# A change to a kernel

A Trainium2 kernel in raw Bass. Each change is traced through the code before it is run; then its result is given, and at the end why.

## The inputs

From the reference program:

~~~python
kernel_name = 'mk_xattn_ffn_d1_seqx_r8_02c0a2'
~~~

The reference program's inputs, by name, type and shape:

~~~text
x: float32 [4, 256, 128]
ctx_512: float32 [4, 64, 64]
L0_xattn_Wk: float32 [128, 128]
L0_xattn_bk: float32 [128]
L0_xattn_Wq: float32 [128, 128]
L0_xattn_bq: float32 [128]
L0_xattn_Wv: float32 [128, 128]
L0_xattn_bv: float32 [128]
L0_xattn_Wck: float32 [64, 128]
L0_xattn_bck: float32 [128]
L0_xattn_Wcq: float32 [128, 128]
L0_xattn_bcq: float32 [128]
L0_xattn_Wcv: float32 [64, 128]
L0_xattn_bcv: float32 [128]
L0_xattn_Wp: float32 [128, 128]
L0_xattn_bp: float32 [128]
L0_ffn_Wr: float32 [128, 32]
L0_ffn_br: float32 [32]
L0_ffn_Wg_s: float32 [128, 64]
L0_ffn_bg_s: float32 [64]
L0_ffn_Wu_s: float32 [128, 64]
L0_ffn_bu_s: float32 [64]
L0_ffn_Wd_s: float32 [64, 128]
L0_ffn_bd_s: float32 [128]
L0_ffn_Wg: float32 [32, 128, 64]
L0_ffn_bg: float32 [32, 64]
L0_ffn_Wu: float32 [32, 128, 64]
L0_ffn_bu: float32 [32, 64]
L0_ffn_Wd: float32 [32, 64, 128]
L0_ffn_bd: float32 [32, 128]
~~~

## The kernel

This version passes the check below. Parts that the changes do not touch are left out, as marked.

~~~python
from contextlib import ExitStack
import concourse.bass as bass
from concourse import mybir
F32 = mybir.dt.float32
F32R = mybir.dt.float32r
BF16 = mybir.dt.bfloat16
ACT = mybir.ActivationFunctionType
ALU = mybir.AluOpType
AX = mybir.AxisListType
P = 128
BATCH, SEQ, C = 4, 256, 128
CTX, CTX_C = 64, 64
HEADS, D = 16, 8
GROUP = 4
GROUPS = HEADS // GROUP
STEPS = BATCH * GROUPS
TOKENS = BATCH * SEQ
CTX_KEYS = BATCH * CTX
TILES = TOKENS // P
CHUNK = 512
CHUNKS = TOKENS // CHUNK
# ... lines 22 to 28 left out
EXPERTS, TOP, INNER = 32, 8, 64
SPREADS = 4
SPREAD_UNITS = 4
PAIRS = EXPERTS // 2
UNITS = PAIRS + 1
SHARED = PAIRS
# ... lines 35 to 40 stand in the diff
ORDER = ((1, BIAS_K), (0, BIAS_Q), (2, BIAS_CQ))
LEAD = 6
LAST = 4
WORK = ([(u, c) for c in range(CHUNKS) for u in range(LEAD)]
        + [(u, c) for u in range(LEAD, UNITS - LAST) for c in range(CHUNKS)]
        + [(u, c) for c in range(CHUNKS) for u in range(UNITS - LAST, UNITS)])
ITEMS = len(WORK)
assert WORK[-1][0] == SHARED
SLOTS = 6
ROUND_STEP = STEPS - SLOTS
LAST_USE = {u: max(n for n, e in enumerate(WORK) if e[0] == u) for u in range(UNITS)}
FIRST_USE = {u: min(n for n, e in enumerate(WORK) if e[0] == u) for u in range(UNITS)}
SPLIT_AT = {LAST_USE[u - SLOTS] + 4: u for u in range(SLOTS, UNITS)}
CHUNK_DONE = [max(n for n, e in enumerate(WORK) if e[1] == c) for c in range(CHUNKS)]
assert all(n < FIRST_USE[u] for n, u in SPLIT_AT.items()) and len(SPLIT_AT) == UNITS - SLOTS
B_NAT0, B_NATC, B_NAT1, B_ST, B_OUT, B_MISC = 0, 1, 2, 4, 6, 7
B_MAX = B_NAT1 + 1
B_GATE, B_UP, B_WIDE = 0, 2, 4
B_QKC, B_VALUE, B_BIAS, B_CK = 4, 7, 2, 3
B_CV = B_OUT
FIRST_BATCHES = 2
def build(nc, x, ctx, w, out):
    with ExitStack() as stack:
        def sb(name, shape, dt=F32, until=None):
            return (until or stack).enter_context(nc.sbuf_tensor(name, shape, dt))
        def sem(name):
            return stack.enter_context(nc.semaphore(name))
        psum = stack.enter_context(nc.psum_tensor("psum", [P, 8, CHUNK], F32))
# ... lines 69 to 72 left out
        fill = sb("fill", [P, CHUNK], BF16)
        minus_half = sb("minus_half", [P, TILES])
        head_mask = sb("head_mask", [P, GROUP])
        spread = sb("spread", [P, PAIRS, P], F32R)
# ... lines 77 to 96 left out
        stats = sb("stats", [P, TILES, 6])
# ... lines 98 to 101 left out
        x1 = sb("x1", [P, TILES, C])
        xT_hi = sb("xT_hi", [P, TOKENS], F32R)
        xT_lo = sb("xT_lo", [P, TOKENS], F32R)
        ctxT = sb("ctxT", [CTX_C, BATCH, 2, CTX])
        value = sb("value", [P, TILES, HEADS, D + 1])
        cvalue = sb("cvalue", [P, BATCH, HEADS // 2, 32 + D + 1])
        row_max = sb("row_max", [P, 2, 4, GROUP], F32R)
        probs = sb("probs", [P, 2, 4, CHUNK])
        o_sb = sb("o_sb", [P, 2, CHUNK])
        r_den = sb("r_den", [P, 16])
        o_norm = sb("o_norm", [P, 2, 4 * PART])
        y_nat = sb("y_nat", [P, 2, 2, C])
        yT_hi = sb("yT_hi", [P, SEQ], F32R)
        yT_lo = sb("yT_lo", [P, SEQ], F32R)
        x2_norm = sb("x2_norm", [P, 2, C])
# ... lines 117 to 122 stand in the diff
        r_top = sb("r_top", [P, 2])
        route = sb("route", [P, 2, 2, P])
        routeT = sb("routeT", [P, TOKENS], F32R)
        with ExitStack() as attention:
            queries = sb("queries", [P, 2, BATCH, 2, SEQ], F32R, until=attention)
# ... lines 128 to 132 left out
            ckey_blocks = sb("ckey_blocks", [P, GROUPS, BATCH, GROUP, CTX], F32R, until=attention)
            ckey_rows = sb("ckey_rows", [P, GROUPS, CTX_KEYS], F32R, until=attention)
            spread_f = sb("spread_f", [P, SPREAD_UNITS, P], until=attention)
        gate = sb("gate", [P, 3, CHUNK])
        gated = sb("gated", [P, 3, CHUNK])
        hid = sb("hid", [P, 3, CHUNK])
# ... lines 139 to 156 left out
        in_ffn = [sem(f"in_ffn{k}") for k in range(SLOTS)]
# ... lines 158 to 196 left out
        fill_set = sem("fill_set")
        have_neg_mean = sem("have_neg_mean")
        max_done = sem("max_done")
        normalized = sem("normalized")
# ... lines 201 to 203 left out
        x2_normed = sem("x2_normed")
        x2T_split = sem("x2T_split")
# ... lines 206 to 211 stand in the diff
        hid_lo_done = sem("hid_lo_done")
        last_hid = sem("last_hid")
# ... lines 214 to 225 left out
        exp_done = sem("exp_done")
        o_copied = sem("o_copied")
# ... lines 228 to 233 stand in the diff
        last_hi = sem("last_hi")
        ffnT_copied = sem("ffnT_copied")
# ... lines 236 to 255 left out
        m_wide = sem("m_wide")
# ... lines 257 to 262 left out
        def bank(n, cols=CHUNK):
            return psum[:, n, 0:cols]
# ... lines 265 to 267 left out
        TAIL = ("y_turn", "project", "x2_turn", "router")
        tail_at = {0: [("x_pair", FIRST_BATCHES)]}
        for b in range(FIRST_BATCHES, BATCH):
            tail_at[2 * b - 3] = [("keys_queries", b)]
# ... lines 272 to 301 stand in the diff
        def projected(b, n, half):
            if n == 0:
                return keys[:, half, tokens(b)]
            return queries[:, half, b, n - 1, :]
        def product_bank(b, n):
            if b < FIRST_BATCHES:
                return bank(B_QKC + n, SEQ)
            half = n % 2
            return psum[:, B_MISC, SEQ * half:SEQ * (half + 1)]
# ... lines 311 to 316 stand in the diff
            return hid_lo_done, VECTOR_LO.index(n) + 1
        def routed(n):
            return sum(u != SHARED for u, _ in WORK[:n])
        def rows_of(n):
            return slice(INNER if WORK[n][0] == SHARED else 0, P)
        HALF = CHUNK // 2
        HALVES = (slice(0, HALF), slice(HALF, CHUNK))
# ... lines 324 to 368 left out
        def load_unit(sp, u):
            slot = u % SLOTS
            if u >= SLOTS:
                sp.wait_ge(ffn_lo, u - SLOTS + 1)
            if u == SHARED:
                sp.dma_start(w_ffn[:, slot, 0, 0:INNER], w["Wg_s"]).then_inc(in_ffn[slot], 16)
                sp.dma_start(w_ffn[:, slot, 0, INNER:P], w["Wu_s"]).then_inc(in_ffn[slot], 16)
                sp.dma_start(w_ffn[INNER:P, slot, 2, :], w["Wd_s"]).then_inc(in_ffn[slot], 16)
                return
            for n, name in enumerate(("Wg", "Wu")):
                sp.dma_start(w_ffn[:, slot, n, :].rearrange("h (e i) -> h e i", e=2),
                             w[name][2 * u:2 * u + 2].rearrange("e h i -> h e i")).then_inc(in_ffn[slot], 16)
            sp.dma_start(w_ffn[:, slot, 2, :],
                         w["Wd"][2 * u:2 * u + 2].rearrange("e i h -> (e i) h")).then_inc(in_ffn[slot], 16)
        @block.sync
        def _(sp):
# ... lines 385 to 397 left out
            for n, name in enumerate(("bv", "bcv")):
                sp.dma_start(b_wide[:, n, :], row(w[name]).to_broadcast([P, C])).then_inc(in_wide, 16)
# ... lines 400 to 418 left out
            sp.dma_start(b_down[0:EXPERTS, :], w["bd"]).then_inc(in_down_bias, 16)
            sp.dma_start(b_down[EXPERTS:2 * EXPERTS, :], w["bd"]).then_inc(in_down_bias, 16)
            sp.dma_start(b_down[2 * EXPERTS:2 * EXPERTS + 1, :], row(w["bd_s"])).then_inc(in_down_bias, 16)
            sp.dma_start(b_wide[:, 2, :], row(w["bp"]).to_broadcast([P, C])).then_inc(in_bp, 16)
            sp.dma_start(b_r[:, :], row(w["br"]).to_broadcast([P, EXPERTS])).then_inc(in_router, 16)
# ... lines 424 to 434 left out
        def _(pool):
            chained = [0]
            def chain(ins):
                chained[0] += 1
                ins.then_inc(g_chain, 1)
                pool.wait_ge(g_chain, chained[0])
# ... lines 441 to 478 left out
            def expand_ctx(g):
                pool.wait_ge(placed_ck[g], 48)
                for j in range(GROUP):
                    blocks, rows, mine = ckey_block(g, j)
                    pool.tensor_tensor(blocks, rows, mine.unsqueeze(2).to_broadcast([ROWS, BATCH, CTX]),
                                       ALU.mult).then_inc(pool_ckey_blocks_set, 1)
# ... lines 485 to 488 left out
            def add_bp(b):
                for t in (2 * b, 2 * b + 1):
                    ins = pool.tensor_tensor(x_sb[:, t, :], x_sb[:, t, :], b_wide[:, 2, :], ALU.add)
# ... lines 492 to 505 left out
            def split_unit(u):
                k = u % SLOTS
                pool.wait_ge(ffn_rounded, u + 1)
                ins = pool.tensor_tensor(w_ffn_lo[:, k, :, :], w_ffn[:, k, :, :], w_ffn_hi[:, k, :, :].bitcast(F32),
                                         ALU.subtract).then_inc(ffn_lo, 1)
            def add_y(i):
                b, g = divmod(i, GROUPS)
                pool.wait_ge(normalized, i + 1)
                if g == 0 and b >= 2:
                    pool.wait_ge(t_y, b - 1)
                pool.tensor_tensor(y_nat[:, b % 2, :, PART * g:PART * (g + 1)],
                                   o_norm[:, i % 2, 0:2 * PART].rearrange("p (t c) -> p t c", t=2),
                                   o_norm[:, i % 2, 2 * PART:4 * PART].rearrange("p (t c) -> p t c", t=2),
                                   ALU.add).then_inc(y_added, 1)
            def tail(name, b):
                if name == "project":
                    pool.wait_ge(var2_ready, b + 1)
                    pool.tensor_tensor(rstd[:, 2 * b:2 * b + 2], var_eps[:, 2 * b:2 * b + 2], minus_half[:, 0:2],
                                       ALU.pow).then_inc(have_rstd, 1)
                    pool.wait_ge(x2_normed, 2 * b + 2)
            for i in range(STEPS):
# ... lines 527 to 536 left out
                for name, b in tail_at.get(i, ()):
                    tail(name, b)
                if i == 0:
# ... lines 540 to 542 left out
                    chain(pool.memset(route[:, :, :, :], 0.0))
                    pool.memset(route[:, :, :, 2 * EXPERTS:2 * EXPERTS + 1], 1.0).then_inc(zeroed, 1)
# ... lines 545 to 548 left out
                    add_bp(i // 2 - 1)
                if i < BATCH:
# ... lines 551 to 560 stand in the diff
                    pool.wait_ge(m_down, n - 2)
# ... lines 562 to 568 stand in the diff
                split_unit(u)
            lower_half(POOL_LO[-1])
        @block.scalar
        def _(act):
# ... lines 573 to 594 left out
            act.copy(ctxT[:, :, 1, :], psum[0:CTX_C, B_VALUE, 0:CTX_KEYS]
                     .rearrange("p (b k) -> p b k", b=BATCH)).then_inc(have_ctxT2, 1)
# ... lines 597 to 627 left out
            def shift(i):
                b, g = divmod(i, GROUPS)
                act.wait_ge(t_max, i + 1)
                act.copy(query_rows[SHIFT_ROW:ROWS, b % 2, g, :, :],
                         psum[0:GROUP, B_MAX, :].rearrange("p (s n) -> p s n", s=2)).then_inc(shift_placed, 1)
            def exps(i, parts):
                if i >= 2:
                    act.wait_ge(m_out, i - 1)
                for c in parts:
                    act.wait_ge(m_st, 4 * i + c + 1)
                    act.activation(probs[:, i % 2, c, :], bank(B_ST + c % 2), ACT.Exp,
                                   scale=SCALE).then_inc(exp_done, 1)
            def copy_out(i):
                act.wait_ge(m_out, i + 1)
                if i >= 2:
                    act.wait_ge(t_out, i - 1)
                act.copy(o_sb[:, i % 2, :], bank(B_OUT)).then_inc(o_copied, 1)
            def round_unit(u):
                k = u % SLOTS
                act.wait_ge(in_ffn[k], 48 * (u // SLOTS + 1))
                if u >= SLOTS:
                    act.wait_ge(m_down, LAST_USE[u - SLOTS] + 1)
                act.copy(w_ffn_hi[:, k, :, :], w_ffn[:, k, :, :]).then_inc(ffn_rounded, 1)
            def tail(name, b):
                if name == "x_pair":
                    act.wait_ge(t_x, b + 1)
                    copy_hi(xT_hi[:, CHUNK:TOKENS], bank(B_MISC), xT_rounded)
                if name == "keys_queries":
                    round_qkc(b, 0)
                    round_qkc(b, 1)
                if name == "cross_values":
                    act.wait_ge(m_v, b + 1)
                    round_qkc(b, 2)
                if name == "y_turn":
                    act.wait_ge(t_y, b + 1)
                    copy_hi(yT_hi[:, :], bank(B_MISC, SEQ), yT_rounded)
                if name == "x2_turn":
                    act.wait_ge(t_x2, b + 1)
                    copy_hi(xT_hi[:, tokens(b)], bank(B_MISC, SEQ), x2T_rounded)
                if name == "route_turn":
                    act.wait_ge(t_route, b + 1)
                    act.copy(routeT[:, tokens(b)], bank(B_MISC, SEQ)).then_inc(routeT_ready, 1)
            def tail_rest(name, b):
                if name == "router":
                    act.wait_ge(logits_ready, b + 1)
                    act.activation(exp_neg[:, :, :], logits[:, :, :], ACT.Exp, scale=-1.0).then_inc(exp_neg_ready, 1)
            def norm(t):
                act.activation(x1[:, t, :], x_sb[:, t, :], ACT.Identity, scale=rstd[:, t:t + 1],
                               bias=neg_mean[:, t:t + 1]).then_inc(x_normed, 1)
# ... lines 677 to 683 stand in the diff
                    for t in range(*NORM_GROUPS[2]):
                        norm(t)
                if i + 1 < STEPS:
                    shift(i + 1)
                exps(i, (1,))
                if i + 3 < STEPS:
# ... lines 690 to 697 left out
                if ROUND_STEP <= i < ROUND_STEP + SLOTS:
                    round_unit(i - ROUND_STEP)
                if i % 2 and 0 <= i // 2 - 3 < SPREADS:
                    k = i // 2 - 3
                    act.wait_ge(have_spread, k + 1)
                    act.copy(spread[:, SPREAD_UNITS * k:SPREAD_UNITS * (k + 1), :],
                             spread_f[:, :, :]).then_inc(spread_copied, 1)
                exps(i, (2, 3))
                for name, b in tail_at.get(i, ()):
                    tail(name, b)
                if i:
                    copy_out(i - 1)
                for name, b in tail_at.get(i, ()):
                    tail_rest(name, b)
# ... lines 712 to 724 stand in the diff
                    act.wait_ge(*keys_of(BATCH - 2 + k, g))
                    act.wait_ge(placed_q[k][g], 96)
            for g in range(GROUPS):
# ... lines 728 to 737 stand in the diff
                        else:
                            act.wait_ge(gated_done, routed(n - 2))
                    of = slice(0, INNER if u == SHARED else P)
# ... lines 741 to 746 stand in the diff
                    if n >= 4:
                        act.wait_ge(m_down, n - 3)
                    act.copy(hid_hi[rows_of(n - 1), (n - 1) % 3, :],
                             hid[rows_of(n - 1), (n - 1) % 3, :]).then_inc(hid_rounded, 1)
                left_over(n, "B")
                left_over(n, "C")
                if n in SPLIT_AT:
                    round_unit(SPLIT_AT[n])
                if n == CHUNK_DONE[0] + 3:
                    act.wait_ge(m_down, CHUNK_DONE[0] + 1)
                    act.copy(ffnT[:, :], bank(6)).then_inc(ffnT_copied, 1)
# ... lines 758 to 765 left out
            for part in HALVES:
                act.copy(ffnT[:, part], bank(7)[:, part]).then_inc(ffnT_copied, 1)
        @block.vector
        def _(dve):
            chained = [0]
            def chain(ins):
                chained[0] += 1
                ins.then_inc(v_chain, 1)
                dve.wait_ge(v_chain, chained[0])
            def norm_stats(src, tiles, done):
# ... lines 776 to 781 left out
                dve.tensor_scalar(var_eps[:, tiles], moments[:, tiles, 1], LN_EPS, None, ALU.add).then_inc(done, 1)
# ... lines 783 to 787 left out
            def norm(k):
                dve.wait_ge(have_rstd, k + 1)
                for t in range(*NORM_GROUPS[k]):
                    dve.tensor_scalar(x1[:, t, :], x_sb[:, t, :], moments[:, t, 0:1], rstd[:, t:t + 1],
                                      ALU.subtract, ALU.mult).then_inc(x_normed, 1)
            def expand(i):
# ... lines 794 to 797 left out
                for j in (0, 1):
                    blocks, rows, mine = key_block(i, j)
                    dve.tensor_scalar(blocks, rows, mine, None, ALU.mult).then_inc(v_blocks_set, 1)
            def expand_ctx(g):
                dve.wait_ge(placed_ck[g], 48)
                for j in (0, 1):
                    blocks, rows, mine = ckey_block(g, j)
                    dve.tensor_scalar(blocks, rows, mine, None, ALU.mult).then_inc(v_ckey_blocks_set, 1)
# ... lines 806 to 808 left out
            dve.memset(fill[:, :], 0.0).then_inc(fill_set, 1)
# ... lines 810 to 814 left out
            dve.tensor_tensor(head_mask[:, :], head_mask[:, :], ident[:, SHIFT_ROW:ROWS], ALU.add).then_inc(have_mask, 1)
# ... lines 816 to 822 left out
            def value_add(dst, src, which, done):
                dve.tensor_tensor(dst, src, which, ALU.add).then_inc(done, 1)
# ... lines 825 to 827 left out
            def split_qkc(b, n):
                bias = ORDER[n][1]
                dve.wait_ge(qkc_rounded, 3 * b + max(n, b >= FIRST_BATCHES) + 1)
                dve.scalar_tensor_tensor(out=projected(b, n, 1), in0=product_bank(b, n),
                                         scalar=bias_cols[:, bias:bias + 1],
                                         in1=projected(b, n, 0).bitcast(F32),
                                         op0=ALU.add, op1=ALU.subtract).then_inc(qkc_split, 1)
# ... lines 835 to 846 left out
            dve.tensor_copy(bias_cols[:, BIAS_Q:BIAS_ROWS],
                            bank(B_BIAS, 4)).then_inc(have_bias_cols, 1)
# ... lines 849 to 852 left out
            dve.scalar_tensor_tensor(out=ckeys[:, 1, :], in0=bank(B_CK, CTX_KEYS),
                                     scalar=bias_cols[:, BIAS_CK:BIAS_CK + 1], in1=ckeys[:, 0, :].bitcast(F32),
                                     op0=ALU.add, op1=ALU.subtract).then_inc(ck_split, 1)
# ... lines 856 to 873 left out
            def maxima(i, outputs=-1):
                to = row_max[:, i % 2, :, :]
# ... lines 876 to 888 left out
                for name, b in between_at.get(i - 2, ()):
                    long_part(name, b)
# ... lines 891 to 901 left out
                if outputs >= 0:
                    normalize(outputs)
# ... lines 904 to 910 stand in the diff
                    dve.wait_ge(y_added, i - 1)
                dve.tensor_tensor(o_norm[:, i % 2, :].rearrange("p (j d) -> p j d", d=D), turned[:, :, 0:D],
                                  r_den[:, :].unsqueeze(2).to_broadcast([P, 16, D]), ALU.mult)\
                   .then_inc(normalized, 1)
            def tail(name, b):
                mine = slice(2 * b, 2 * b + 2)
                if name == "x_pair":
                    dve.wait_ge(xT_rounded, b + 1)
                    lo_half(xT_lo[:, CHUNK:TOKENS], bank(B_MISC), xT_hi[:, CHUNK:TOKENS], xT_split)
                if name == "keys_queries":
                    split_qkc(b, 0)
                    split_qkc(b, 1)
                if name == "cross_values":
                    split_qkc(b, 2)
                    values(b)
                if name == "y_turn":
                    dve.wait_ge(yT_rounded, b + 1)
                    lo_half(yT_lo[:, :], bank(B_MISC, SEQ), yT_hi[:, :], yT_split)
                if name == "project":
                    dve.wait_ge(m_proj, b + 1)
                    dve.wait_ge(have_x_bp, b + 1)
                    dve.tensor_tensor(x1[:, mine, :], bank(B_MISC, SEQ).rearrange("p (t c) -> p t c", t=2),
                                      x_sb[:, mine, :], ALU.add).then_inc(x1_ready, 1)
                if name == "x2_turn":
                    dve.wait_ge(x2T_rounded, b + 1)
                    lo_half(xT_lo[:, tokens(b)], bank(B_MISC, SEQ), xT_hi[:, tokens(b)],
                            x2T_split)
                if name == "router":
                    dve.wait_ge(m_router, b + 1)
                    dve.tensor_tensor(logits[:, :, :], bank(B_MISC, 2 * EXPERTS).rearrange("p (t e) -> p t e", t=2),
                                      b_r[:, :].unsqueeze(1).to_broadcast([P, 2, EXPERTS]),
                                      ALU.add).then_inc(logits_ready, 1)
            def tail_rest(name, b):
                mine = slice(2 * b, 2 * b + 2)
# ... lines 945 to 959 stand in the diff
                    dve.wait_ge(have_rstd, len(NORM_GROUPS) + b + 1)
                    for t in range(2):
# ... lines 962 to 967 stand in the diff
                                             in1=affinity[:, :, :], op0=ALU.is_lt, op1=ALU.mult)
                    chain(dve.tensor_scalar(top_sum[:, :], top_sum[:, :], 1e-9, None, ALU.add))
                    chain(dve.reciprocal(r_top[:, :], top_sum[:, :]))
                    chain(dve.tensor_tensor(affinity[:, :, :], affinity[:, :, :],
                                            r_top[:, :].unsqueeze(2).to_broadcast([P, 2, EXPERTS]), ALU.mult))
                    if b >= 2:
                        dve.wait_ge(t_route, b - 1)
                    if b == 0:
                        dve.wait_ge(zeroed, 4)
                    to = route[:, b % 2, :, :]
                    chain(dve.tensor_copy(to[:, :, 0:EXPERTS].bitcast(F32R), affinity[:, :, :]))
                    dve.tensor_tensor(to[:, :, EXPERTS:2 * EXPERTS], affinity[:, :, :], to[:, :, 0:EXPERTS],
                                      ALU.subtract).then_inc(route_ready, 1)
            dve.wait_ge(t_ffn_bias, 1)
            dve.tensor_copy(bias_cols[:, 0:2 * UNITS],
                            psum[:, B_BIAS, GROUP:GROUP + 2 * UNITS]).then_inc(have_ffn_bias, 1)
# ... lines 984 to 991 left out
            dve.scalar_tensor_tensor(out=neg_mean[:, rest], in0=moments[:, rest, 0], scalar=-1.0, in1=rstd[:, rest],
                                     op0=ALU.mult, op1=ALU.mult).then_inc(have_neg_mean, 1)
# ... lines 994 to 998 left out
            for i in range(STEPS):
                if i + 3 < STEPS:
                    expand(i + 3)
# ... lines 1002 to 1014 stand in the diff
                    tail(name, b)
# ... lines 1016 to 1022 left out
            def residual(c, part, turned, done):
                first = (CHUNK * c + part.start) // P
                tiles = slice(first, first + (part.stop - part.start) // P)
                dve.wait_ge(t_ffn, done)
# ... lines 1027 to 1043 stand in the diff
                k, rows = n % 3, rows_of(n)
# ... lines 1045 to 1052 stand in the diff
                    dve.wait_ge(gate_done, n + 1)
# ... lines 1054 to 1061 stand in the diff
                    dve.wait_ge(hid_rounded, n - 2)
                    dve.wait_ge(*lo_done(n - 3))
                if u != SHARED:
                    dve.wait_ge(m_wide, routed(n + 1))
                    dve.wait_ge(gated_done, routed(n + 1))
                    dve.tensor_tensor(hid[:, n % 3, :], gated[:, n % 3, :], bank(B_WIDE + n % 2),
                                      ALU.mult).then_inc(hid_done, 1)
                else:
                    for h, part in enumerate((slice(0, CHUNK),) if n < LAST_ITEM else HALVES):
                        dve.wait_ge(gate_done, n + 1 + h)
                        dve.scalar_tensor_tensor(out=hid[INNER:P, n % 3, part],
                                                 in0=psum[INNER:P, B_GATE + n % 2, part],
                                                 scalar=bias_cols[INNER:P, BIAS_UP + u:BIAS_UP + u + 1],
                                                 in1=gate[INNER:P, n % 3, part], op0=ALU.add, op1=ALU.mult
                                                 ).then_inc(hid_done if n < LAST_ITEM else last_hid, 1)
                left_over(n, "C")
# ... lines 1078 to 1094 left out
        def _(pe):
            misc_read = []
            def take_misc(reader, count):
                if misc_read:
                    pe.wait_ge(*misc_read.pop())
                if reader:
                    misc_read.append((reader, count))
# ... lines 1102 to 1112 left out
            def project(b):
# ... lines 1114 to 1140 left out
            pe.wait_ge(fill_set, 1)
# ... lines 1142 to 1156 left out
            pe.transpose(bank(B_BIAS, 4), qkc_bias[:, :], ident[0:4, 0:4]).then_inc(t_bias, 1)
# ... lines 1158 to 1171 left out
            def natural(i, output=-1):
# ... lines 1173 to 1191 left out
                def tile_1():
# ... lines 1193 to 1195 left out
                    masked(bank(B_MAX), 1, 1).then_inc(m_nat, 1)
                masked(bank(B_NAT0), 0, 0).then_inc(m_nat, 1)
# ... lines 1198 to 1227 left out
            def scores(i, c):
# ... lines 1229 to 1233 left out
                to = B_ST + c % 2
# ... lines 1235 to 1249 left out
            def attend_self(i):
                b, g = divmod(i, GROUPS)
                if i:
                    pe.wait_ge(o_copied, i)
                else:
                    pe.wait_ge(have_cvalue, 2)
                pe.wait_ge(have_value, b + 1)
                pe.wait_ge(selected, 2 * i + 1)
                for j in range(GROUP):
                    pe.matmul(psum[32 * j:32 * j + D + 1, B_OUT, 0:SEQ], value[:, 2 * b, GROUP * g + j, :],
                              probs[:, i % 2, j // 2, SEQ * (j % 2):SEQ * (j % 2 + 1)], start=True, stop=False,
                              skip_group_check=True)
                pe.wait_ge(selected, 2 * i + 2)
                for j in range(GROUP):
                    pe.matmul(psum[32 * j:32 * j + D + 1, B_OUT, P:SEQ], value[:, 2 * b + 1, GROUP * g + j, :],
                              probs[:, i % 2, 2, P * j:P * (j + 1)], start=False, stop=True, skip_group_check=True)
            def attend_context(i):
                b, g = divmod(i, GROUPS)
                pe.wait_ge(exp_done, 4 * i + 4)
                for j in range(2):
                    ins = pe.matmul(psum[64 * j:64 * j + 32 + D + 1, B_OUT, SEQ:2 * SEQ],
                                    cvalue[:, b, 2 * g + j, :], probs[:, i % 2, 3, SEQ * j:SEQ * (j + 1)],
                                    start=False, stop=True, skip_group_check=True)
# ... lines 1273 to 1281 stand in the diff
                reader = {"x_pair": xT_split, "keys_queries": qkc_split, "cross_values": have_value, "y_turn": yT_split, "project": x1_ready,
                          "x2_turn": x2T_split, "router": logits_ready,
                          "route_turn": routeT_ready}[name]
                take_misc(reader, 3 * b + 2 if name == "keys_queries" else b + 1)
                if name == "x_pair":
                    pe.wait_ge(x_normed, TILES)
                    for k in range(2 * b, TILES):
                        ins = pe.transpose(psum[:, B_MISC, P * (k % 4):P * (k % 4 + 1)], x1[:, k, :], ident[:, :])
# ... lines 1290 to 1328 left out
            project(1)
            turn_max(0)
            natural(1)
            for i in range(STEPS):
# ... lines 1333 to 1338 left out
                if i + 1 < STEPS:
                    turn_max(i + 1)
                if i + 2 < STEPS:
                    natural(i + 2, i - 2)
                    scores(i, 2)
# ... lines 1344 to 1349 stand in the diff
                for name, b in tail_at.get(i, ()):
# ... lines 1351 to 1369 stand in the diff
                cols = slice(c * CHUNK, (c + 1) * CHUNK)
# ... lines 1371 to 1373 left out
                if n >= 2:
                    pe.wait_ge(gate_done, n - 1)
                    if WORK[n - 2][0] == SHARED:
# ... lines 1377 to 1382 stand in the diff
                    u, c = WORK[n]
                    k = u % SLOTS
                    cols = slice(c * CHUNK, (c + 1) * CHUNK)
                    if n < LAST_ITEM:
                        project_gate(n)
                    left_over(n, "A")
                    if u != SHARED:
                        if n >= 2:
                            pe.wait_ge(gated_done, routed(n - 1))
# ... lines 1392 to 1404 stand in the diff
                    m = n - 2
                    u, c = WORK[m]
                    k = u % SLOTS
                    cols = slice(c * CHUNK, (c + 1) * CHUNK)
                    y = bank(6 + c)
                    rows = rows_of(m)
# ... lines 1411 to 1416 stand in the diff
                        pe.wait_ge(*lo_done(m))
                        product3(y, w_ffn_hi[rows, k, 2, :], w_ffn_lo[rows, k, 2, :], hid_hi[rows, m % 3, :],
                                 hid_lo[rows, m % 3, :], start=False, stop=u == UNITS - 1).then_inc(m_down, 1)
                    else:
                        for h, part in enumerate(HALVES):
                            pe.wait_ge(last_lo, h + 1)
# ... lines 1423 to 1428 stand in the diff
            for h, part in enumerate(HALVES):
                turn_ffn(pe, part, bank(h), 2 + h)
# ... lines 1431 to 1451 left out
~~~

## The check

Each version is built for the chip and then run in the instruction-level simulator with its race detector on. The run must end, and the outputs must be finite and agree with the reference within bounds. A version can fail by a data race, a semaphore race, a deadlock, NaN or inf, wrong values, a read of memory that it has not written, or a refusal by the build. The simulator fills memory that was never written with NaN and refuses most reads of bytes that still belong to an earlier tile.

## Change 1, to the kernel above

~~~diff
--- before.py
+++ after.py
@@ -35,6 +35,7 @@
 SCALE = float(1.0 / D ** 0.5)
 LN_EPS = 1e-5
 MASKED = -1e30
+TINY = 1.37e-30
 BIAS_GATE, BIAS_UP = 0, UNITS
 BIAS_Q, BIAS_K, BIAS_CQ, BIAS_CK = range(2 * UNITS, 2 * UNITS + 4)
 BIAS_ROWS = 2 * UNITS + 4
@@ -117,6 +118,8 @@
         logits = sb("logits", [P, 2, EXPERTS])
         exp_neg = sb("exp_neg", [P, 2, EXPERTS])
         affinity = sb("affinity", [P, 2, EXPERTS])
+        r_logits = sb("r_logits", [P, 2, EXPERTS])
+        silu_table = sb("silu_table", [P, 1])
         top = sb("top", [P, 2, TOP])
         not_top = sb("not_top", [P, 2, EXPERTS])
         top_sum = sb("top_sum", [P, 2])
@@ -206,6 +209,7 @@
         w_r_split = sem("w_r_split")
         b_down_split = sem("b_down_split")
         logits_ready = sem("logits_ready")
+        logits_guarded = sem("logits_guarded")
         route_ready = sem("route_ready")
         gated_done = sem("gated_done")
         hid_done = sem("hid_done")
@@ -228,6 +232,7 @@
         yT_rounded = sem("yT_rounded")
         x2T_rounded = sem("x2T_rounded")
         exp_neg_ready = sem("exp_neg_ready")
+        silu_ready = sem("silu_ready")
         routeT_ready = sem("routeT_ready")
         gate_done = sem("gate_done")
         hid_rounded = sem("hid_rounded")
@@ -272,30 +277,41 @@
             tail_at[2 * b - 2] = [("cross_values", b)]
         late_at = {}
         between_at = {}
-        for b in range(BATCH - 1):
+        for b in range(BATCH - 2):
             for n, name in enumerate(TAIL):
                 tail_at.setdefault(4 * b + 6 + n, []).append((name, b))
             between_at[4 * b + 8] = [("norm", b)]
-            late_at[4 * b + 11] = [("route_turn", b)]
-        beside = {(0, "A"): ("attend", STEPS - 1),
-                  (0, "B"): ("turn_out", STEPS - 2),
-                  (1, "A"): ("x2_turn", BATCH - 2),
-                  (1, "B"): ("router", BATCH - 2),
-                  (1, "C"): ("turn_out", STEPS - 1),
-                  (2, "A"): ("y_turn", BATCH - 1),
-                  (2, "B"): ("project", BATCH - 1),
-                  (3, "A"): ("route_turn", BATCH - 2),
-                  (4, "A"): ("x2_turn", BATCH - 1),
-                  (4, "B"): ("router", BATCH - 1),
-                  (6, "A"): ("route_turn", BATCH - 1)}
-        v_beside = {(0, "B"): ("norm", BATCH - 2),
-                    (1, "C"): ("router", BATCH - 2),
-                    (2, "A"): ("weights", BATCH - 2),
-                    (2, "C"): ("project", BATCH - 1),
-                    (3, "B"): ("norm", BATCH - 1),
-                    (4, "C"): ("router", BATCH - 1),
-                    (5, "A"): ("weights", BATCH - 1)}
-        assert max(beside) <= (LEAD, "A")
+        late_at[11] = [("route_turn", 0)]
+        late_at[STEPS - 3] = [("y_turn", 2)]
+        tail_at[STEPS - 2] = [("project", 2)]
+        between_at[STEPS - 1] = [("norm", 2)]
+        tail_at[STEPS - 1] = [("x2_turn", 2), ("route_turn", 1)]
+        pe_beside = {(0, "A"): [("attend", STEPS - 1), ("turn_out", STEPS - 2), ("router", 2)],
+                     (0, "B"): [("turn_out", STEPS - 1)],
+                     (1, "B"): [("y_turn", 3)],
+                     (2, "C"): [("project", 3)],
+                     (3, "C"): [("route_turn", 2)],
+                     (4, "A"): [("x2_turn", 3)],
+                     (4, "C"): [("router", 3)],
+                     (LEAD, "B"): [("route_turn", 3)]}
+        act_beside = {(0, "B"): [("router", 2)],
+                      (1, "B"): [("y_turn", 3)],
+                      (4, "A"): [("x2_turn", 3)],
+                      (4, "B"): [("route_turn", 2)],
+                      (5, "A"): [("router", 3)],
+                      (LEAD, "A"): [("route_turn", 3)]}
+        v_beside = {(0, "A"): [("turn_out", STEPS - 2), ("router", 2)],
+                    (0, "B"): [("turn_out", STEPS - 1)],
+                    (1, "B"): [("top", 2)],
+                    (2, "A"): [("y_turn", 3)],
+                    (2, "B"): [("weights", 2)],
+                    (3, "A"): [("project", 3), ("stats", 3)],
+                    (3, "B"): [("norm", 3)],
+                    (4, "A"): [("x2_turn", 3)],
+                    (5, "A"): [("router", 3)],
+                    (5, "B"): [("top", 3)],
+                    (5, "C"): [("weights", 3)]}
+        RSTD_ITEM = 2
         LAST_ITEM = ITEMS - 1
         POOL_LO = [*range(8), LAST_ITEM - 2]
         VECTOR_LO = [n for n in range(LAST_ITEM) if n not in POOL_LO]
@@ -311,6 +327,8 @@
         def value_bank(b):
             half = b >= FIRST_BATCHES
             return psum[:, B_VALUE, SEQ * half:SEQ * (half + 1)]
+        def turned_bank(i):
+            return {STEPS - 2: B_ST + 1, STEPS - 1: B_OUT}.get(i, B_MISC)
         def lo_done(n):
             if n in POOL_LO:
                 return pool_lo_done, POOL_LO.index(n) + 1
@@ -551,10 +569,11 @@
                     pass
                 elif i % 2 and i // 2 - 2 < SPREADS:
                     make_spread(i // 2 - 2)
-                if ROUND_STEP <= i < ROUND_STEP + SLOTS:
+                if ROUND_STEP <= i < STEPS - 1:
                     split_unit(i - ROUND_STEP)
             add_y(STEPS - 2)
             add_y(STEPS - 1)
+            split_unit(SLOTS - 1)
             def lower_half(n):
                 pool.wait_ge(hid_rounded, n + 1)
                 if n >= 3:
@@ -562,7 +581,7 @@
                 pool.tensor_tensor(hid_lo[:, n % 3, :], hid[:, n % 3, :], hid_hi[:, n % 3, :].bitcast(F32),
                                    ALU.subtract).then_inc(pool_lo_done, 1)
             for n in POOL_LO[:-1]:
-                if ("project", BATCH - 1) in [beside.get((n, slot)) for slot in "ABC"]:
+                if n == RSTD_ITEM:
                     tail("project", BATCH - 1)
                 lower_half(n)
             for u in range(SLOTS, UNITS):
@@ -677,7 +696,7 @@
             shift(0)
             expand_ctx(1)
             expand(2)
-            for i in range(STEPS):
+            for i in range(STEPS - 2):
                 exps(i, (0,))
                 if i == 0:
                     act.wait_ge(have_neg_mean, 1)
@@ -712,13 +731,26 @@
                 for name, b in late_at.get(i, ()):
                     tail(name, b)
             def left_over(n, slot):
-                name, b = beside.get((n, slot), ("", 0))
-                if name == "attend":
-                    copy_out(b)
-                tail(name, b)
-                name, b = v_beside.get((n, slot), ("", 0))
-                if name == "router":
-                    tail_rest(name, b)
+                for name, b in act_beside.get((n, slot), ()):
+                    if name == "router":
+                        act.wait_ge(logits_guarded, b - 1)
+                        act.activation(exp_neg[:, :, :], logits[:, :, :], ACT.Silu).then_inc(silu_ready, 1)
+                    else:
+                        tail(name, b)
+            i = STEPS - 2
+            exps(i, (0,))
+            shift(i + 1)
+            exps(i, (1,))
+            copy_out(i - 1)
+            exps(i, (2, 3))
+            i = STEPS - 1
+            exps(i, (0, 1))
+            round_unit(SLOTS - 2)
+            copy_out(i - 1)
+            exps(i, (2, 3))
+            for name, b in tail_at[i]:
+                if name == "x2_turn":
+                    tail(name, b)
             act.wait_ge(have_ffn_bias, 1)
             for k in range(2):
                 for g in range(GROUPS):
@@ -728,10 +760,15 @@
                 act.wait_ge(placed_ck[g], 48)
             for g in range(1, GROUPS):
                 act.wait_ge(pool_placed_k[g], 48)
+            act.wait_ge(fill_set, 1)
+            act.activation(silu_table[:, :], fill[:, 0:1], ACT.Silu)
+            copy_out(i)
             for n in range(ITEMS + 1):
                 if n < ITEMS:
                     u, _ = WORK[n]
                     act.wait_ge(m_gate, n + 1)
+                    if n == 1:
+                        round_unit(SLOTS - 1)
                     if n >= 3:
                         if WORK[n - 3][0] == SHARED:
                             act.wait_ge(hid_done, n - 2)
@@ -741,6 +778,8 @@
                     for part in (slice(0, CHUNK),) if n < LAST_ITEM else HALVES:
                         act.activation(gate[rows_of(n), n % 3, part], psum[of, B_GATE + n % 2, part], ACT.Silu,
                                        bias=bias_cols[of, BIAS_GATE + u:BIAS_GATE + u + 1]).then_inc(gate_done, 1)
+                if n == 0:
+                    tail("route_turn", 1)
                 left_over(n, "A")
                 if 1 <= n <= LAST_ITEM:
                     act.wait_ge(hid_done, n)
@@ -904,7 +943,7 @@
                 dve.wait_ge(m_nat, 3 * i + 3)
                 tile_1()
             def normalize(i):
-                turned = bank(B_MISC).rearrange("p (j d) -> p j d", d=32)
+                turned = bank(turned_bank(i)).rearrange("p (j d) -> p j d", d=32)
                 dve.wait_ge(t_out, i + 1)
                 chain(dve.reciprocal(r_den[:, :].unsqueeze(2), turned[:, :, D:D + 1]))
                 if i >= 2:
@@ -945,15 +984,22 @@
                 if name == "project":
                     dve.wait_ge(x1_ready, b + 1)
                     norm_stats(x1, mine, var2_ready)
-                if name == "router":
+                if name == "router" and b >= 2:
+                    dve.wait_ge(logits_ready, b + 1)
+                    dve.tensor_scalar(logits[:, :, :], logits[:, :, :], TINY, None, ALU.add).then_inc(logits_guarded, 1)
+                    dve.wait_ge(logits_guarded, b - 1)
+                    dve.reciprocal(r_logits[:, :, :], logits[:, :, :])
+                if name == "router" and b < 2:
                     dve.wait_ge(exp_neg_ready, b + 1)
                     chain(dve.tensor_scalar(exp_neg[:, :, :], exp_neg[:, :, :], 1.0, None, ALU.add))
                     chain(dve.reciprocal(affinity[:, :, :], exp_neg[:, :, :]))
-                    for t in range(2):
-                        ins = dve.max(top[:, t, :], affinity[:, t, :])
-                    chain(ins)
-                    for t in range(2):
-                        dve.match_replace(not_top[:, t, :], top[:, t, :], affinity[:, t, :], -1.0)
+                    best_of()
+            def best_of():
+                for t in range(2):
+                    ins = dve.max(top[:, t, :], affinity[:, t, :])
+                chain(ins)
+                for t in range(2):
+                    dve.match_replace(not_top[:, t, :], top[:, t, :], affinity[:, t, :], -1.0)
             def long_part(name, b):
                 mine = slice(2 * b, 2 * b + 2)
                 if name == "norm":
@@ -962,6 +1008,10 @@
                         k = 2 * b + t
                         dve.tensor_scalar(x2_norm[:, t, :], x1[:, k, :], moments[:, k, 0:1], rstd[:, k:k + 1],
                                           ALU.subtract, ALU.mult).then_inc(x2_normed, 1)
+                if name == "top":
+                    dve.wait_ge(silu_ready, b - 1)
+                    chain(dve.tensor_tensor(affinity[:, :, :], exp_neg[:, :, :], r_logits[:, :, :], ALU.mult))
+                    best_of()
                 if name == "weights":
                     chain(dve.tensor_reduce(top_sum[:, :], top[:, :, :], AX.X, ALU.add))
                     dve.scalar_tensor_tensor(out=affinity[:, :, :], in0=not_top[:, :, :], scalar=0.0,
@@ -1002,13 +1052,15 @@
                 if i + 2 < STEPS:
                     maxima(i + 2, i - 2)
                 else:
-                    normalize(i - 2)
+                    if i == STEPS - 2:
+                        long_part("weights", 1)
                     for name, b in between_at.get(i, ()):
                         long_part(name, b)
+                    normalize(i - 2)
                 for name, b in tail_at.get(i, ()):
                     tail(name, b)
-                if ("router", (i - 10) // 4) in tail_at.get(i - 1, ()):
-                    long_part("weights", (i - 10) // 4)
+                if ("router", 0) in tail_at.get(i - 1, ()):
+                    long_part("weights", 0)
                 for name, b in tail_at.get(i, ()):
                     tail_rest(name, b)
                 for name, b in late_at.get(i, ()):
@@ -1027,17 +1079,17 @@
                 dve.tensor_tensor(result[:, tiles, :], turned.rearrange("p (t h) -> p t h", h=C),
                                   x1[:, tiles, :], ALU.add).then_inc(result_ready, 1)
             def left_over(n, slot):
-                name, b = v_beside.get((n, slot), ("", 0))
-                if name == "norm":
-                    long_part(name, b)
-                name, b = beside.get((n, slot), ("", 0))
-                if name == "turn_out":
-                    normalize(b)
-                tail(name, b)
-                name, b = v_beside.get((n, slot), ("", 0))
-                if name == "weights":
-                    long_part(name, b)
-                tail_rest(name, b)
+                for name, b in v_beside.get((n, slot), ()):
+                    if name == "turn_out":
+                        normalize(b)
+                    elif name == "stats":
+                        tail_rest("project", b)
+                    elif name in ("top", "weights", "norm"):
+                        long_part(name, b)
+                    else:
+                        tail(name, b)
+                        if name == "router":
+                            tail_rest(name, b)
             def lower_half(n):
                 dve.wait_ge(hid_rounded, n + 1)
                 dve.wait_ge(m_down, n - 2)
@@ -1045,8 +1097,6 @@
                 lo_half(hid_lo[rows, k, :], hid[rows, k, :], hid_hi[rows, k, :], hid_lo_done)
             for n in range(ITEMS):
                 left_over(n, "A")
-                if n == 0:
-                    left_over(n, "B")
                 u, _ = WORK[n]
                 if u != SHARED:
                     dve.wait_ge(m_up, routed(n + 1))
@@ -1054,8 +1104,7 @@
                     dve.scalar_tensor_tensor(out=gated[:, n % 3, :], in0=bank(B_UP + n % 2),
                                              scalar=bias_cols[:, BIAS_UP + u:BIAS_UP + u + 1],
                                              in1=gate[:, n % 3, :], op0=ALU.add, op1=ALU.mult).then_inc(gated_done, 1)
-                if n:
-                    left_over(n, "B")
+                left_over(n, "B")
                 if n - 1 in VECTOR_LO and n < LAST_ITEM:
                     lower_half(n - 1)
                 if n >= 3:
@@ -1273,9 +1322,11 @@
                 ins.then_inc(m_out, 1)
             def turn_out(i):
                 pe.wait_ge(o_copied, i + 1)
-                take_misc(normalized, i + 1)
+                to = turned_bank(i)
+                if to == B_MISC:
+                    take_misc(normalized, i + 1)
                 for n in range(4):
-                    ins = pe.transpose(psum[:, B_MISC, P * n:P * (n + 1)], o_sb[:, i % 2, P * n:P * (n + 1)],
+                    ins = pe.transpose(psum[:, to, P * n:P * (n + 1)], o_sb[:, i % 2, P * n:P * (n + 1)],
                                        ident[:, :])
                 ins.then_inc(t_out, 1)
             def tail(name, b):
@@ -1344,6 +1395,7 @@
                     scores(i, 3)
                 else:
                     attend_self(i - 1)
+                    attend_context(i - 1)
                     turn_out(i - 2)
                     scores(i, 2)
                     scores(i, 3)
@@ -1351,19 +1403,18 @@
                     tail(name, b)
                 if i and i + 2 < STEPS:
                     attend_self(i - 1)
-                if i:
                     attend_context(i - 1)
                 for name, b in late_at.get(i, ()):
                     tail(name, b)
             def left_over(n, slot):
-                name, b = beside.get((n, slot), ("", 0))
-                if name == "attend":
-                    attend_self(b)
-                    attend_context(b)
-                elif name == "turn_out":
-                    turn_out(b)
-                elif name:
-                    tail(name, b)
+                for name, b in pe_beside.get((n, slot), ()):
+                    if name == "attend":
+                        attend_self(b)
+                        attend_context(b)
+                    elif name == "turn_out":
+                        turn_out(b)
+                    else:
+                        tail(name, b)
             def project_gate(n):
                 u, c = WORK[n]
                 k = u % SLOTS
@@ -1377,6 +1428,16 @@
                         pe.wait_ge(hid_done, n - 1)
                 product3(bank(B_GATE + n % 2), w_ffn_hi[:, k, 0, :], w_ffn_lo[:, k, 0, :], xT_hi[:, cols],
                          xT_lo[:, cols]).then_inc(m_gate, 1)
+            def spread_routes(n):
+                u, c = WORK[n]
+                if u == 0:
+                    pe.wait_ge(routeT_ready, 2 * c + 2)
+                if n == 1:
+                    pe.wait_ge(normalized, STEPS - 1)
+                if n >= 2:
+                    pe.wait_ge(hid_done, n - 1)
+                pe.matmul(bank(B_WIDE + n % 2), spread[:, u, :], routeT[:, c * CHUNK:(c + 1) * CHUNK], start=True,
+                          stop=True).then_inc(m_wide, 1)
             pe.wait_ge(b_down_split, 1)
             for n in range(ITEMS + 2):
                 if n < ITEMS:
@@ -1392,13 +1453,8 @@
                         product3(bank(B_UP + n % 2), w_ffn_hi[:, k, 1, :], w_ffn_lo[:, k, 1, :], xT_hi[:, cols],
                                  xT_lo[:, cols]).then_inc(m_up, 1)
                     left_over(n, "B")
-                    if u == 0:
-                        pe.wait_ge(routeT_ready, 2 * c + 2)
-                    if u != SHARED:
-                        if n >= 2:
-                            pe.wait_ge(hid_done, n - 1)
-                        pe.matmul(bank(B_WIDE + n % 2), spread[:, u, :], routeT[:, cols], start=True,
-                                  stop=True).then_inc(m_wide, 1)
+                    if u != SHARED and n != LEAD:
+                        spread_routes(n)
                 if n == LAST_ITEM - 1:
                     project_gate(LAST_ITEM)
                 if n >= 2:
@@ -1411,6 +1467,8 @@
                     if u == 0:
                         if c:
                             take_misc(None, 0)
+                        else:
+                            pe.wait_ge(normalized, STEPS)
                         pe.matmul(y, b_down_hi[:, :], routeT[:, cols], start=True, stop=False, skip_group_check=True)
                         pe.matmul(y, b_down_lo[:, :], routeT[:, cols], start=False, stop=False, skip_group_check=True)
                     if m < LAST_ITEM:
@@ -1423,6 +1481,8 @@
                             ins = product3(y[:, part], w_ffn_hi[rows, k, 2, :], w_ffn_lo[rows, k, 2, :],
                                            hid_hi[rows, m % 3, part], hid_lo[rows, m % 3, part], start=False)
                         ins.then_inc(m_down, 1)
+                if n == LEAD:
+                    spread_routes(n)
                 left_over(n, "C")
                 if n == CHUNK_DONE[0] + 4:
                     turn_ffn(pe, slice(0, CHUNK), bank(6), 1)
~~~

### Trace

1. The diff, in order.
   - Constant `TINY`. New SBUF `r_logits` (64 fp32 columns) and `silu_table` (1 column). New semaphores `logits_guarded` and `silu_ready`.
   - The schedule tables: `beside` splits into `pe_beside`, `act_beside` and `v_beside`. `tail_at`, `late_at` and `between_at` change for steps 13 to 15.
   - `turned_bank`: step 14 goes to bank 5, step 15 to bank 6, all others to bank 7.
   - Pool: `split_unit(5)` moves after the `add_y` calls, and the rstd work for batch 3 sits at item 2.
   - ScalarE: the step loop stops at 14 and steps 14 and 15 are written out. A Silu reads `fill`, `round_unit(4)` and `round_unit(5)` move, and `route_turn 1` comes after gate 0.
   - VectorE: `normalize` uses `turned_bank`. The router for b >= 2 becomes silu(x) times 1/x. The "top" part is new, and `left_over` walks lists.
   - TensorE: `turn_out` uses `turned_bank`, `attend_context` moves at steps 14 and 15, and `spread_routes` is deferred at item 6. New waits on `normalized` are added.

2. Space. `r_logits` adds 256 bytes and `silu_table` 4 bytes per partition. The growth is small, so no sum is formed.

3. Step 14. TensorE runs `attend_self(13)`, `attend_context(13)`, `turn_out(12)`, `scores(14,2)`. Can ScalarE block it?
   - ScalarE runs exps(14,0), shift(15), exps(14,1), `copy_out(13)`, exps(14,2/3).
   - `copy_out(13)` waits `m_out` >= 14, which `attend_context(13)` gives before `scores(14,2)`.
   - `attend_self(13)` waits `o_copied` >= 13, from `copy_out(12)` at step 13. Closed by that copy.

4. Step 15. VectorE runs norm 2 and then `normalize(13)`.
   - Norm 2 waits `have_rstd`, from Pool's tail at step 14. That tail waits `var2_ready` >= 3, from VectorE's step 14.
   - Pool then waits `x2_normed` >= 6, which the same norm gives. No cycle among the printed lines.
   - Pool's `split_unit(4)` waits `ffn_rounded` >= 5, from `round_unit(SLOTS - 2)` after exps(15,(0,1)). Pool's lines 527 to 536 are left out, so the placement of `selected` is not visible.

5. Bank 7 is passed through `take_misc`. Each use first does `pe.wait_ge(*misc_read.pop())` on the previous use's reader, then records its own. In `tail`, this call stands before every branch, so it also precedes the transposes of an x2 turn.
   - Step 15: `turn_out(13)` (reader `normalized` 14), `x2_turn 2` (`x2T_split` 3), `route_turn 1` (`routeT_ready` 2).
   - Item 0, slot A: attend 15, `turn_out(14)` in bank 5, then `router 2`, which waits `routeT_ready` >= 2.

6. Does `router 2` at (0,"A") stall for ever?
   - ScalarE does `copy_out(15)` (`m_out` 16, from attend 15), then gate 0 (`m_gate` 1, from `project_gate(0)`), then `tail("route_turn", 1)`.
   - All of those producers precede `router 2` on TensorE, so `routeT_ready` reaches 2. It closes.

7. Are banks 5 and 6 free when the turned outputs land, and when they are reused?
   - Bank 5 last held scores (15,3). `attend_context(15)` waits `exp_done` >= 64 before `turn_out(14)`.
   - Wide item 1 writes bank 5 after `normalized` >= 15.
   - `turn_out(15)` writes bank 6 after `o_copied` >= 16. Down item 0 writes bank 6 after `normalized` >= 16. Both close.

8. The following bank-7 uses.
   - (1,"B") `y_turn 3` waits `logits_ready` 3, which VectorE gives at (0,"A").
   - (2,"C") `project 3` waits `yT_split` 4. VectorE gives it at (2,"A") after ScalarE's `yT_rounded` at (1,"B").
   - (3,"C") `route_turn 2` waits `x1_ready` 4, from VectorE at (3,"A"). `route_ready` 3 comes from weights 2 at (2,"B"). It then records the reader `(routeT_ready, 3)`.

9. The next use is (4,"A") `x2_turn 3`. Nothing uses bank 7 between them: item 4 starts with `project_gate(4)` and `left_over(4,"A")`. So TensorE waits `routeT_ready` >= 3 before it issues the transposes that raise `t_x2` to 4. Who raises `routeT_ready` to 3?
   - The only increment is `act.copy(routeT[:, tokens(b)], ...).then_inc(routeT_ready, 1)` in ScalarE's `tail`, once per batch. Batches 0 and 1 give 2; batch 2 must give the third.
   - `act_beside` places it at `(4, "B"): [("route_turn", 2)]`.

10. What does ScalarE do before (4,"B")?
    - In item 4 it runs gate 4, whose `m_gate` >= 5 TensorE supplies from `project_gate(4)`.
    - `left_over(4,"A")` then gives `("x2_turn", 3)`. Its first line is `act.wait_ge(t_x2, b + 1)`, that is `t_x2` >= 4.
    - Slot "B" comes only after slot "A" and the `hid_rounded` copy in the same stream.

11. Could `t_x2` reach 4 some other way? Each earlier batch accounts for one count: ScalarE waits 1, 2 and 3 for batches 0, 1 and 2. The x2 turns stand at steps 8, 12 and 15 and then at (4,"A"), so the fourth is the blocked one. Its transposes are in lines left out, but they follow the printed `take_misc` wait on TensorE's own stream.

12. The cycle is therefore: TensorE at (4,"A") waits `routeT_ready` >= 3, and ScalarE produces that at (4,"B"). ScalarE at (4,"A") waits `t_x2` >= 4, and TensorE produces that after its own wait. Neither wait depends on timing. In the old table `route_turn 2` stood at (3,"A") for TensorE and ScalarE alike, ahead of both x2 turns at (4,"A"), so the order agreed. Now TensorE has route 2 before x2 3 while ScalarE has x2 3 before route 2.

13. The remaining places, briefly.
    - At (LEAD,"B") `route_turn 3` waits `logits_ready` 4, from VectorE at (5,"A"). ScalarE's (6,"A") copy needs only `t_route` 4. This is consistent, and the deferred wide product of item 6 comes later.
    - Silu router values: `TINY` keeps a zero logit's reciprocal finite (about 7e29), and silu of it, about 0.7e-30, multiplies back to 0.5.
    - `silu_table` reads `fill` after `fill_set`.

14. Is `r_logits` ordered between its write and its read? For batch 2, `normalize(15)` has a chained reciprocal in between. For batch 3, the reciprocal at (5,"A") has no increment, and only the gated product of item 5 lies before the read at (5,"B"). `silu_ready` >= 2 depends on `logits_guarded`, which precedes that reciprocal. The Trainium skill's Vector engine page says a same-engine read-after-write is not made safe by the drain, though it also reports that one intervening op removes the stale read. This is a possible race, but it sits at item 5, past the point that both engines reach.

15. Weighing. The cycle at item 4 is certain on every schedule and comes before the doubtful `r_logits` read at item 5. The run is expected to stop with TensorE on `routeT_ready` and ScalarE on `t_x2`, and the other engines starving behind them.

Verdict before the run: it deadlocks (chance of passing: 3 in 100).

### Result

The version deadlocked.

~~~text
DeadlockException: Deadlock detected!
simulate(): machine quiescent with 7 timeline(s) still parked — deadlock:
  Core 0: PE waits for ACT, ACT waits for PE.
  Core 0: PE is stuck at I-3294 (EventSemaphore, just before kernel.py:1365): routeT_ready (Sem216) is 2 and must be >= 3. ACT I-1035 (TensorCopy, kernel.py:688) would add 1, but comes 3 instructions after I-1030, where ACT is stuck; 1 more instruction would add to it.
  Core 0: ACT is stuck at I-1030 (TensorCopy, kernel.py:612): t_x2 (Sem236) is 3 and must be >= 4. PE I-3296 (Matmult, kernel.py:1365) would add 1, but comes 2 instructions after I-3294, where PE is stuck.
  Core 0: SP is stuck at I-245 (DMACopy, kernel.py:397): ffn_lo (Sem161) is 6 and must be >= 7. PL I-540 (TensorTensor, kernel.py:527) would add 1, but comes 10 instructions after I-525, where PL is stuck; 10 more instructions would add to it.
  Core 0: PL is stuck at I-525 (EventSemaphore, just before kernel.py:581): hid_rounded (Sem218) is 3 and must be >= 4. ACT I-1033 (TensorCopy, kernel.py:788) would add 1, but comes 2 instructions after I-1030, where ACT is stuck; 29 more instructions would add to it.
  Core 0: DVE is stuck at I-1796 (TensorTensor, kernel.py:823): x2T_rounded (Sem213) is 3 and must be >= 4. ACT I-1030 (TensorCopy, kernel.py:612) would add 1, but ACT is stuck at it.
~~~

## Trying a fix

Steps 9 to 12 found this. PE at kernel.py:1365 holds `routeT_ready` at 2, needing 3. ACT at kernel.py:612 holds `t_x2` at 3, needing 4. SP, PL and DVE queue behind. A repair must put route 2 before x2 3 on ScalarE. The chained reciprocal answers step 14's doubt.

~~~diff
--- before.py
+++ after.py
@@ -297,6 +297,5 @@
         act_beside = {(0, "B"): [("router", 2)],
                       (1, "B"): [("y_turn", 3)],
-                      (4, "A"): [("x2_turn", 3)],
-                      (4, "B"): [("route_turn", 2)],
+                      (4, "A"): [("route_turn", 2), ("x2_turn", 3)],
                       (5, "A"): [("router", 3)],
                       (LEAD, "A"): [("route_turn", 3)]}
@@ -989,5 +988,5 @@
                     dve.tensor_scalar(logits[:, :, :], logits[:, :, :], TINY, None, ALU.add).then_inc(logits_guarded, 1)
                     dve.wait_ge(logits_guarded, b - 1)
-                    dve.reciprocal(r_logits[:, :, :], logits[:, :, :])
+                    chain(dve.reciprocal(r_logits[:, :, :], logits[:, :, :]))
                 if name == "router" and b < 2:
                     dve.wait_ge(exp_neg_ready, b + 1)
~~~

ScalarE copies route 2 after gate 4. Its `t_route` count comes from TensorE's (3,"C"), ahead of `project_gate(4)`, so the copy brings no new blocking wait and lifts `routeT_ready` to 3 before the wait on `t_x2`. The chained reciprocal orders `r_logits` before both reads and only counts `v_chain` once more per batch. No space is added. Items 5 and 6 trace closed; accuracy of the Silu router and left-out lines remain the risk. Chance of passing: 84 in 100.

The patched version passed the check.

The run confirms that the swapped order removes the deadlock and that the whole program passes; the patched version was not run on a chip. Moving `route_turn` 2 ahead of `x2_turn` 3 cures the cycle and keeps the change's separate tables. The `chain` on the reciprocal was not tested alone, so its need is unproven; it gives up VectorE's freedom to go on before that reciprocal completes. The try says that a repair must put route 2 before x2 3 on ScalarE, which is too strong. Putting `x2_turn` 3 before `route_turn` 2 in `pe_beside` would make the two orders agree as well; that form was not run.

## Why change 1 failed

The deciding rule comes from the code: an engine's stream stops at its wait, so two engines that hand one bank back and forth have to take its jobs in the same order. Before the change, one `beside` table drove both engines, with `("route_turn", BATCH - 2)` at `(3, "A")` ahead of `x2_turn` 3. On a chip the same waits would hang (not run).

The trace in hindsight. The verdict before the run was right. Steps 9 to 12 decided it and hold. The left-out lines noted in steps 4 and 11 did not decide the case; the message confirms that the blocked TensorE stream holds the increment of `t_x2`. The first result left open the doubt of step 14, because that run stopped at item 4. The patched version chains the reciprocal, so its pass does not show whether the unchained form would be reported.

To carry over. When one schedule table shared by several engines is split into a table per engine, list the jobs that pass through one bank in each engine's order, and check that no engine waits for a later job before it releases the earlier one.
